# A change to a kernel

A Trainium2 kernel in raw Bass. Each change is traced through the code before it is run; then its result is given, and at the end why.

## The inputs

From the reference program:

~~~python
kernel_name = 'mk_xattn_ffn_d2_seqx_r8_8b6f01'
~~~

The reference program's inputs, by name, type and shape:

~~~text
x: float32 [4, 256, 512]
ctx_1024: float32 [4, 64, 128]
_lenS2: int32 [4]
mask_SxS2_ff0: float32 [256, 64]
L0_ffn_gate_q: int32 [1792, 512]
L0_ffn_gate_s: float32 [1792, 4]
L0_ffn_up_q: int32 [1792, 512]
L0_ffn_up_s: float32 [1792, 4]
L0_ffn_down_q: int32 [512, 1792]
L0_ffn_down_s: float32 [512, 14]
L1_xattn_L_sy: float32 [64, 64]
L1_xattn_L_gy_w: float32 [64, 128]
L1_xattn_L_gy_b: float32 [64]
L1_xattn_L_yy_w: float32 [512, 64]
L1_xattn_L_yy_b: float32 [512]
L1_xattn_L_ys: float32 [256, 512]
L1_xattn_L_ss: float32 [256, 64]
L1_xattn_L_gs_w: float32 [256, 128]
L1_xattn_L_gs_b: float32 [256]
L1_xattn_Wa_s: float32 [64, 64]
L1_xattn_Wa_h: float32 [64, 128]
L1_xattn_ba: float32 [64]
L1_xattn_conv_w: float32 [10, 1, 101]
L1_xattn_Wa_f: float32 [64, 10]
L1_xattn_va: float32 [64]
L1_ffn_gate_w: float32 [16, 512]
L1_ffn_u: float32 [896, 512]
L1_ffn_g: float32 [896, 512]
L1_ffn_d: float32 [512, 896]
~~~

## The kernel

This version passes the check below. Parts that the changes do not touch are left out, as marked.

~~~python
from contextlib import ExitStack
import numpy as np
import concourse.bass as bass
from concourse import mybir
ALU = mybir.AluOpType
ACT = mybir.ActivationFunctionType
F32 = mybir.dt.float32
F16 = mybir.dt.float16
BF16 = mybir.dt.bfloat16
I32 = mybir.dt.int32
U32 = mybir.dt.uint32
AX = mybir.AxisListType
P = 128
B, S, H = 4, 256, 512
T, D = 64, 128
NCH = 2
CL = S // NCH
KT = H // P
HEADS, HD = 32, 16
I0, IT0 = 1792, 14
NE, EI = 16, 56
I1, IT1 = NE * EI, NE * EI // P
WSCALE = 256.0
J = 64
KW = 101
FCH = 10
TH = T // 2
NF = T
BIG = 1.0e30
EPS = 1e-5
def shape_constants():
# ... lines 32 to 34 left out
    ker = np.zeros((3, P, KW))
# ... lines 36 to 50 left out
    fwd4 = np.tile(fwd.T, (B, 1))
# ... lines 52 to 54 left out
    return {
# ... lines 56 to 61 left out
        "c_iota": np.tile(np.arange(NE, dtype=f32), (P, 1)),
        "c_time": np.tile(np.arange(T, dtype=f32), (B, 1)),
        "c_time2": np.stack([np.tile(np.arange(TH), B), np.tile(np.arange(TH, T), B)]).astype(f32),
        "c_gatescale": np.stack([np.where(np.arange(P) < J, 1.0, 2.0), np.ones(P)], 1).astype(f32),
        "c_batchsel": (bm[None] == four).astype(f32),
        "c_half_batch": np.concatenate([np.repeat(np.eye(2), B, 1), np.tile(-2 * BIG * (np.arange(B)[None] != four), (1, 2))]).astype(f32),
    }
def build(nc, a, out):
    with ExitStack() as ctx:
        def sb(name, shape, dt=F32):
            return ctx.enter_context(nc.sbuf_tensor(name, shape, dt))
        def sem(name):
            return ctx.enter_context(nc.semaphore(name))
        x_sb = sb("x_sb", [P, NCH * B, H])
        xn = sb("xn", [P, 2, H])
        xT = sb("xT", [P, KT, B * CL])
        stats = sb("stats", [P, 2, 6])
        mv = sb("mv", [P, 2, 2])
# ... lines 80 to 82 left out
        krep = sb("krep", [P, KT, B, T])
# ... lines 84 to 91 left out
        interT = sb("interT", [P, IT0, B * CL])
        tanh_sb = sb("tanh_sb", [P, 2, 512])
        act_sb = sb("act_sb", [P, 2, 512])
        lys = sb("lys", [P, KT, 256])
        gbias = sb("gbias", [P, 2])
        gscale = sb("gscale", [P, 2])
        rin = sb("rin", [P, S, 8])
        ident = sb("ident", [P, P])
        identb = sb("identb", [P, P], BF16)
        ctxT = sb("ctxT", [P, 2, P])
        wahT = sb("wahT", [P, J])
        ba2 = sb("ba2", [P, 1])
        lgsT = sb("lgsT", [P, 256])
        lgyT = sb("lgyT", [P, J])
# ... lines 106 to 109 left out
        convw = sb("convw", [FCH, KW])
        wafT = sb("wafT", [FCH, J])
# ... lines 112 to 117 left out
        ker = sb("ker", [KW, 3, P])
        u_sb = sb("u_sb", [KW, J])
        uh = sb("uh", [P, 2, P])
        enc = sb("enc", [P, P])
        enc3 = sb("enc3", [P, 3, P], BF16)
        hg = sb("hg", [P, 2, 256])
        otmp = hg[:].rearrange("p h g -> p (h g)")
        hg3 = interT[:, 7:9, :].rearrange("p a n -> p (a n)").bitcast(BF16)[:, 0:1536].rearrange("p (j h g) -> p j h g", j=3, h=2)
        hy = sb("hy", [P, 2, J])
        onesb = sb("onesb", [P, P], BF16)
        lens = sb("lens", [B, 1], I32)
# ... lines 129 to 169 left out
        reuse = sscale[:].rearrange("p a b -> p (a b)")
        ahist = reuse[:, 0:S * 8].rearrange("p (l b) -> p l b", b=8)
        shist = reuse[0:J, S * 8:S * 12].rearrange("p (l b) -> p l b", b=B)
        uT = reuse[0:J + 1, S * 12:S * 12 + B * CL].rearrange("p (b l) -> p b l", b=B)
        rin_free = rin[:].rearrange("p l b -> p (l b)").rearrange("p (g n) -> p g n", g=4)
        scores = [interT[:, 0:4, :], rin_free]
        pT = [interT[:, 4:6, :], reuse[:, 0:1024].rearrange("p (i n) -> p i n", i=2)]
        xT_tile = [interT[:, 13, :].rearrange("p (k t) -> p k t", k=KT), reuse[:, 1024:1536].rearrange("p (k t) -> p k t", k=KT)]
        more = interT[:, 6:13, :].rearrange("p a n -> p (a n)").rearrange("p (i n) -> p i n", i=2)
        scales = [sscale[:, 0, :], sscale[:, 1, :], more[:, 0, :], more[:, 1, :]]
        ahist2 = ahist.rearrange("p (i two) b -> p i two b", two=2)
        shist2 = shist.rearrange("p (i two) b -> p i two b", two=2)
        rin2 = rin[:].rearrange("p (i two) b -> p i two b", two=2)
        bank = [ctx.enter_context(nc.psum_tensor(f"bank{i}", [P, 512], F32)) for i in range(8)]
        nw = KT * I0
        words = wbig[:].bitcast(F16).rearrange("p (n two) -> p two n", two=2)
        def in_tiles(ap, k):
            return ap.rearrange("p (k o) -> p k o", k=k)
        wg, wu, wd = [[in_tiles(words[:, part, lo:hi], k) for part in (1, 0)]
                      for lo, hi, k in ((0, nw, KT), (nw, 2 * nw, KT), (2 * nw, 2 * nw + IT0 * H, IT0))]
        x_part = [in_tiles(xT[:].rearrange("p k t -> p (k t)").bitcast(F16)[:, i * KT * B * CL:(i + 1) * KT * B * CL], KT) for i in range(2)]
# ... lines 191 to 213 left out
        SETUP = 25
        DPART = [(0, 3), (3, 6), (6, 9), (9, 12), (12, 14)]
        STEPS = 10
        def weight_slice(n):
            if n < 8:
                lo, size = n * I0, I0
            else:
                i0, i1 = DPART[n - 8]
                lo, size = 2 * nw + i0 * H, (i1 - i0) * H
            return (scales[n % 4][:, 0:size], wbig[:, lo:lo + size].bitcast(I32), words[:, 1, lo:lo + size], words[:, 0, lo:lo + size])
        def slices_at(k, g):
            if k == 0:
                return [0] if g == 3 else []
            return [4 * k - 3 + g] if k < B and g < 4 else []
        def scores_of(k):
            return scores[k % 2 if k < B else 1]
        def ln_of(k):
            return k if k < B else B + k
        def attention_bank(k, kind, n):
            if k < B:
                return bank[2 * kind + n % 2]
            return bank[(k + (0, 1, 1 + KT)[kind] + (n % 4)) % 2]
        def chunk_steps(c, tile_steps):
            tiles = [tile_steps(c * B + b) for b in range(B)]
            for b in range(B):
                for j in range(STEPS):
                    if c == 0 and b > 0 and j < STEPS // 2:
                        continue
                    next(tiles[b])
                    yield
                    if c == 0 and b + 1 < B and j >= STEPS // 2:
                        next(tiles[b + 1])
                        yield
# ... lines 247 to 302 left out
        def _(pool):
# ... lines 304 to 310 left out
            def rstd_of(n):
                pool.wait_ge(s["mv_ready"], n + 1)
                nc.gpsimd.tensor_scalar(vareps[:], mv[:, n % 2, 1:2], EPS, None, ALU.add).then_inc(s["vareps_ready"], 1)
                pool.wait_ge(s["vareps_ready"], n + 1)
                nc.gpsimd.tensor_tensor(rstd[:, n % 2, :], vareps[:], minus_half[:], ALU.pow).then_inc(s["rstd_ready"], 1)
            pool.wait_ge(s["attn_in"], 16 * 12)
            def low_part(n):
                product, _, high, low = weight_slice(n)
                pool.wait_ge(s["high_ready"], n + 1)
                nc.gpsimd.tensor_tensor(low, product, high, ALU.subtract).then_inc(s["low_ready"], 1)
            def key_block(k, kt):
                n = k * KT + kt
                if n >= 2:
                    pool.wait_ge(s["score_done"], n - 1)
                nc.gpsimd.tensor_tensor(
                    kbd[:, n % 2, :].rearrange("p (h t) -> p h t", h=8),
                    krep[:, kt, k % B, :].unsqueeze(1).broadcast_to([P, 8, T]),
                    headsel[:].unsqueeze(2).broadcast_to([P, 8, T]), ALU.mult).then_inc(s["kbd_ready"], 1)
            def attention(k):
                key_block(k, 0)
                key_block(k, 1)
                yield
                for kt in range(KT):
                    if kt + 2 < KT:
                        key_block(k, kt + 2)
                    if kt == 2 and k % B + 1 < B:
                        rstd_of(ln_of(k + 1))
                    yield
                for g in range(4):
                    for n in slices_at(k, g):
                        if n % 2 == 0:
                            low_part(n)
                    yield
                yield
# ... lines 345 to 347 left out
            for j in range(B, 2 * B):
                rstd_of(j)
            def hidden_low(base, other=None):
                for it in range(IT0):
                    n = base + it
                    if other is not None:
                        for _ in range(6 if it == 0 else 3):
                            next(other, None)
                    pool.wait_ge(s["ih_ready"], n + 1)
                    nc.gpsimd.tensor_tensor(i_part[1][:, it, :], act_sb[:, n % 2, :], i_part[0][:, it, :], ALU.subtract).then_inc(s["inter_done"], 1)
            rstd_of(2 * B)
            hidden_low(0, chunk_steps(1, attention))
            for j in range(3 * B, 5 * B):
                rstd_of(j)
            hidden_low(IT0)
            for j in range(5 * B, 6 * B):
                rstd_of(j)
            pool.wait_ge(s["setup_in"], 16 * SETUP)
            nc.gpsimd.tensor_scalar(lssT[:, 0:J], lssT[:, 0:J], 0.5, None, ALU.mult)
            nc.gpsimd.tensor_scalar(lssT[:, 2 * J:4 * J], lssT[:, 2 * J:4 * J], 0.5, None, ALU.mult)
            nc.gpsimd.tensor_scalar(lsyT[:], lsyT[:], 0.5, None, ALU.mult)
            nc.gpsimd.tensor_scalar(wasT[:], wasT[:], 0.5, None, ALU.mult)
            nc.gpsimd.tensor_scalar(lgsT[:, J:2 * J], lgsT[:, J:2 * J], 2.0, None, ALU.mult).then_inc(s["scale_ready"], 1)
            nc.gpsimd.memset(xs[:], 0.0)
            nc.gpsimd.memset(s2[:], 0.0).then_inc(s["s_ready"], 1)
# ... lines 373 to 383 left out
            nc.gpsimd.tensor_copy(vae[J:P, 1, :], va2[J:P, 0:1].broadcast_to([J, B])).then_inc(s["setup_v"], 1)
            pool.wait_ge(s["setup_v"], 1)
            nc.gpsimd.tensor_copy(identb[:], ident[:]).then_inc(s["hist_done"], 4)
            with pool.Fori(0, S // 2) as i:
                for par in range(2):
                    l = i * 2 + par
                    pool.wait_ge(s["s_ready"], l + 1)
# ... lines 391 to 398 left out
        def _(dve):
            chain = [0]
            def link(ins):
                chain[0] += 1
                ins.then_inc(s["chain"], 1)
                dve.wait_ge(s["chain"], chain[0])
            def layernorm(n, k):
                if n >= 2:
                    dve.wait_ge(s["tr_done"], n - 1)
                q = n % 2
                link(nc.vector.bn_stats(stats[:, q, :], x_sb[:, k, :]))
                nc.vector.bn_aggr(mv[:, q, :], stats[:, q, :]).then_inc(s["mv_ready"], 1)
                dve.wait_ge(s["rstd_ready"], n + 1)
                nc.vector.tensor_scalar(xn[:, q, :], x_sb[:, k, :], mv[:, q, 0:1], rstd[:, q, 0:1],
                                        ALU.subtract, ALU.mult).then_inc(s["ln_ready"], 1)
            def dequantise(n):
                product, integers, _, _ = weight_slice(n)
                dve.wait_ge(w_in[min(n // 4, 2)], 16)
                dve.wait_ge(w_sc[n % 4], 16 * (n // 4 + 1))
                nc.vector.scalar_tensor_tensor(product, integers, WSCALE, product, ALU.mult, ALU.mult).then_inc(s["product_ready"], 1)
            def low_part(n):
                product, _, high, low = weight_slice(n)
                dve.wait_ge(s["high_ready"], n + 1)
                nc.vector.tensor_tensor(low, product, high, ALU.subtract).then_inc(s["low_odd"], 1)
            def input_low(n, b):
                dve.wait_ge(s["xT_ready"], n + 1)
                nc.vector.tensor_tensor(x_part[1][:, :, b * CL:(b + 1) * CL], bank[n % 2][:].rearrange("p (k t) -> p k t", k=KT),
                                        x_part[0][:, :, b * CL:(b + 1) * CL], ALU.subtract).then_inc(s["xl_ready"], 1)
            def attention(k):
                c, b = divmod(k, B)
                sc = scores_of(k)
                yield
                for kt in range(KT):
                    n = k * KT + kt
                    dve.wait_ge(s["score_done"], n + 1)
                    before = k - (2 if c == 0 else 1)
                    if kt == 0 and before >= 0:
                        dve.wait_ge(s["pt_done"], 4 * (before + 1))
                    v = sc[:, kt, :].rearrange("p (h t) -> p h t", h=8)
                    link(nc.vector.scalar_tensor_tensor(
                        v, attention_bank(k, 1, n)[:].rearrange("p (h t) -> p h t", h=8), 0.25,
                        mask_sb[:, c:c + 1, :].broadcast_to([P, 8, T]), ALU.mult, ALU.add))
                    sc_max = smax[:, kt * 8:(kt + 1) * 8]
                    link(nc.vector.tensor_reduce(sc_max, v, AX.X, ALU.max))
                    nc.vector.tensor_tensor(v, v, sc_max.unsqueeze(2).broadcast_to([P, 8, T]), ALU.subtract).then_inc(s["sub_done"], 1)
                    if kt == 2 and b + 1 < B:
                        layernorm(ln_of(k + 1), k + 1)
                    yield
                for g in range(4):
                    for n in slices_at(k, g):
                        dequantise(n)
                        if n >= 2 and n % 2 == 0:
                            low_part(n - 1)
                    yield
                dve.wait_ge(s["av_part"], 4 * (k + 1))
                for h in range(2):
                    o = bank[6 + h][:, 0:272].rearrange("p (h e) -> p h e", e=17)
                    r = rsum[:, 16 * h:16 * h + 16]
                    link(nc.vector.reciprocal(r.unsqueeze(2), o[:, :, 16:17]))
                    link(nc.vector.tensor_tensor(otmp[:, 256 * h:256 * h + 256].rearrange("p (h d) -> p h d", d=HD), o[:, :, 0:HD],
                                                 r.unsqueeze(2).broadcast_to([P, 16, HD]), ALU.mult))
                nc.vector.tensor_tensor(x_sb[:, k, :], x_sb[:, k, :], otmp, ALU.add).then_inc(s["attn_done"], 1)
                dve.wait_ge(s["attn_done"], k + 1)
                yield
            def swiglu(base, tiles, expert_weights, other=None):
                for it in range(tiles):
                    n = base + it
                    if other is not None:
                        for _ in range(3):
                            next(other, None)
                    dve.wait_ge(s["th_done"], n + 1)
                    q = n % 2
                    if n >= 2:
                        dve.wait_ge(s["inter_done"], n - 1)
                    link(nc.vector.scalar_tensor_tensor(act_sb[:, q, :], tanh_sb[:, q, :], 1.0, bank[2 + q][:], ALU.add, ALU.mult))
                    if expert_weights:
                        link(nc.vector.scalar_tensor_tensor(act_sb[:, q, :], act_sb[:, q, :], 0.5, bank[4 + q][:], ALU.mult, ALU.mult))
                        nc.vector.tensor_tensor(interT[:, it, :], act_sb[:, q, :], bank[q][:], ALU.mult).then_inc(s["inter_done"], 1)
                    else:
                        nc.vector.scalar_tensor_tensor(act_sb[:, q, :], act_sb[:, q, :], 0.5 / WSCALE ** 2, bank[4 + q][:],
                                                       ALU.mult, ALU.mult).then_inc(s["act_ready"], 1)
            added = [0]
            def add_residual(k, bk, ready, count, scale=1.0):
                dve.wait_ge(ready, count)
                added[0] += 1
                nc.vector.scalar_tensor_tensor(x_sb[:, k, :], bk[:], scale, x_sb[:, k, :], ALU.mult, ALU.add).then_inc(s["x_added"], 1)
                dve.wait_ge(s["x_added"], added[0])
            dve.wait_ge(x_in[0], 16)
            layernorm(0, 0)
# ... lines 488 to 494 left out
            dve.wait_ge(x_in[1], 16)
            layernorm(ln_of(B), B)
            swiglu(0, IT0, False, chunk_steps(1, attention))
            for b in range(B):
                add_residual(b, bank[6 + b % 2], s["down_done"], b + 1, 1 / WSCALE)
                layernorm(3 * B + b, b)
            for b in range(B):
                layernorm(4 * B + b, B + b)
                if b > 0:
                    input_low(4 * B + b - 1, b - 1)
            input_low(5 * B - 1, B - 1)
            swiglu(IT0, IT0, False)
            for b in range(B):
                add_residual(B + b, bank[6 + b % 2], s["down_done"], B + b + 1, 1 / WSCALE)
                layernorm(5 * B + b, B + b)
            dve.wait_ge(s["setup_in"], 16 * SETUP)
            nc.vector.tensor_copy(lensf[:], lens[:])
            link(nc.vector.tensor_copy(lens2f[:], lens2[:]))
# ... lines 513 to 517 left out
            nc.vector.tensor_copy(etr[:], etr_f[:])
            nc.vector.tensor_copy(bsel[:], bsel_f[:]).then_inc(s["mask_ready"], 1)
            def in_parts(dst, src):
                for j in range(3):
                    link(nc.vector.tensor_copy(dst[:, j], src))
                    if j < 2:
                        link(nc.vector.tensor_tensor(src, src, dst[:, j], ALU.subtract))
            dve.wait_ge(s["scale_ready"], 1)
            in_parts(lss3[:], lssT[:])
            dve.wait_ge(s["setup_v"], 1)
            in_parts(vae3[:], vae[:].rearrange("p h b -> p (h b)"))
            dve.wait_ge(s["setup_cp"], 2)
            in_parts(enc3[:], enc[:])
            in_parts(hg3, hg[:])
            nc.vector.tensor_copy(mv[0:1, 0, 0:1], mv[0:1, 0, 1:2]).then_inc(s["part_ready"], 1)
            def by_half(ap):
                return ap.rearrange("p (o b) -> p o b", o=2)
            with dve.Fori(0, S // 2) as i:
                for par in range(2):
# ... lines 537 to 539 left out
                    dve.wait_ge(s["th_full"], l + 1)
                    nc.vector.tensor_tensor(th_lo, th, th_hi, ALU.subtract).then_inc(s["th_lo_ready"], 1)
                    dve.wait_ge(s["eb_done"], l + 1)
                    nc.vector.tensor_reduce(nmx[:], bank[2][:, 0:T], AX.X, ALU.max, negate=True).then_inc(s["mx_ready"], 1)
                    dve.wait_ge(s["ex_ready"], l + 1)
                    nc.vector.tensor_tensor(el[:], ex[:, par, :], eh[:], ALU.subtract).then_inc(s["el_ready"], 1)
                    dve.wait_ge(s["sum_done"], l + 1)
                    nc.vector.reciprocal(rinv[:, par, :], bank[5][:, 8:12]).then_inc(s["rinv_ready"], 1)
# ... lines 548 to 551 left out
                    def spread(h):
                        return nc.vector.tensor_tensor(qv[:, h, :, :], inv[:].unsqueeze(1).broadcast_to([P, B, TH]),
                                                       ahn[:, 4 * h:4 * h + 4].unsqueeze(2).broadcast_to([P, B, TH]), ALU.mult)
# ... lines 555 to 601 left out
        def _(act):
            def copy_xT(n, b):
                act.wait_ge(s["tr_done"], n + 1)
                dst = x_part[0] if n // B in (1, 4) else xT
                nc.scalar.activation(dst[:, :, b * CL:(b + 1) * CL], bank[n % 2][:].rearrange("p (k t) -> p k t", k=KT), ACT.Copy).then_inc(s["xT_ready"], 1)
            def attention(k):
                c, b = divmod(k, B)
                n = ln_of(k)
                act.wait_ge(s["tr_done"], n + 1)
                if b > 0:
                    act.wait_ge(s["score_done"], KT * k)
                nc.scalar.activation(xT_tile[c],
                                     attention_bank(k, 0, n)[:].rearrange("p (k t) -> p k t", k=KT), ACT.Copy).then_inc(s["xT_ready"], 1)
                yield
                sc = scores_of(k)
                for kt in range(KT):
                    act.wait_ge(s["sub_done"], k * KT + kt + 1)
                    nc.scalar.activation(sc[:, kt, :], sc[:, kt, :], ACT.Exp).then_inc(s["exp_done"], 1)
                    yield
                for g in range(4):
                    n = 4 * k + g
                    act.wait_ge(s["pt_done"], n + 1)
                    if n >= 2:
                        act.wait_ge(s["av_part"], n - 1)
                    nc.scalar.activation(pT[c][:, n % 2, :], attention_bank(k, 2, n)[:], ACT.Copy).then_inc(s["pt_copied"], 1)
                    for n in slices_at(k, g):
                        product, _, high, _ = weight_slice(n)
                        act.wait_ge(s["product_ready"], n + 1)
                        nc.scalar.activation(high, product, ACT.Copy).then_inc(s["high_ready"], 1)
                    yield
                yield
            def hidden_high(n, it):
                act.wait_ge(s["act_ready"], n + 1)
                nc.scalar.activation(i_part[0][:, it, :], act_sb[:, n % 2, :], ACT.Copy).then_inc(s["ih_ready"], 1)
            def tanh_gate(base, tiles, other=None):
                first = tiles == IT0
                for it in range(tiles):
                    n = base + it
                    if other is not None:
                        for _ in range(3):
                            next(other, None)
                    act.wait_ge(s["gu_done"], n + 1)
                    if n >= 2:
                        act.wait_ge(s["act_ready"] if n < 2 * IT0 else s["inter_done"], n - 1)
                    nc.scalar.activation(tanh_sb[:, n % 2, :], bank[2 + n % 2][:], ACT.Tanh,
                                         scale=0.5 / WSCALE if first else 0.5).then_inc(s["th_done"], 1)
                    if first and it > 0:
                        hidden_high(n - 1, it - 1)
                if first:
                    hidden_high(base + tiles - 1, tiles - 1)
            for _ in chunk_steps(0, attention):
                pass
            for c in range(NCH):
                for b in range(B):
                    copy_xT(B + 3 * B * c + b, b)
                tanh_gate(c * IT0, IT0, chunk_steps(1, attention) if c == 0 else None)
                for b in range(B):
                    copy_xT((3 + 2 * c) * B + b, b)
                if c == 0:
                    act.wait_ge(s["rec_in"], 48)
                    for gp in range(2):
                        last = nc.scalar.activation(gbias[:, gp:gp + 1], gbias[:, gp:gp + 1], ACT.Copy, scale=gscale[:, gp:gp + 1])
                    last.then_inc(s["achain"], 1)
                    act.wait_ge(s["achain"], 1)
                for gp in range(2):
                    act.wait_ge(s["rec_done"], 2 * c + gp + 1)
                    nc.scalar.activation(rin[:, c * CL:(c + 1) * CL, gp * 4:gp * 4 + 4].rearrange("p l b -> p b l"),
                                         bank[4 + gp][:].rearrange("p (b l) -> p b l", b=B), ACT.Identity,
                                         bias=gbias[:, gp:gp + 1], scale=gscale[:, gp:gp + 1]).then_inc(s["rin_ready"], 1)
            act.wait_ge(s["setup_mm"], 1)
            act.wait_ge(s["setup_in"], 16 * SETUP)
            nc.scalar.activation(u_sb[:], bank[0][0:KW, 0:J], ACT.Copy).then_inc(s["setup_cp"], 1)
            act.wait_ge(s["setup_mm"], 2)
            nc.scalar.activation(enc[:], bank[1][:, 0:P], ACT.Identity, bias=ba2[:, 0:1])
            nc.scalar.activation(hg[:], bank[2][:].rearrange("p (h g) -> p h g", h=2), ACT.Copy)
            nc.scalar.activation(hy[:], bank[3][:, 0:P].rearrange("p (h g) -> p h g", h=2), ACT.Copy)
            nc.scalar.activation(uh[:], bank[4][:, 0:256].rearrange("p (h g) -> p h g", h=2), ACT.Copy).then_inc(s["setup_cp"], 1)
            with act.Fori(0, S // 2) as i:
                for par in range(2):
                    l = i * 2 + par
                    act.wait_ge(s["pre_done"], l + 1)
                    nc.scalar.activation(th_hi, bank[par][:, 0:P], ACT.Tanh).then_inc(s["th_s"], 1)
                    nc.scalar.activation(th, bank[par][:, 0:P], ACT.Tanh).then_inc(s["th_full"], 1)
                    act.wait_ge(s["et_done"], l + 1)
                    act.wait_ge(s["mx_ready"], l + 1)
                    nc.scalar.activation(eh[:], bank[3][:, 0:8], ACT.Exp, bias=nmx[:, 0:1]).then_inc(s["eh_ready"], 1)
                    nc.scalar.activation(ex[:, par, :], bank[3][:, 0:8], ACT.Exp, bias=nmx[:, 0:1]).then_inc(s["ex_ready"], 1)
                    act.wait_ge(s["g_ready"], l + 1)
                    nc.scalar.activation(xs[:, par, 4:12], gat[J:P, :], ACT.Tanh, scale=0.5)
                    nc.scalar.activation(tfi[:], gat[0:J, :], ACT.Tanh, scale=0.5).then_inc(s["tg_ready"], 1)
                    act.wait_ge(s["c_ready"], l + 1)
                    nc.scalar.activation(tc_sb[:], xs[:, 1 - par, 0:4], ACT.Tanh, scale=0.5).then_inc(s["tc_ready"], 1)
            act.wait_ge(s["fin_in"], 48)
            for c in range(NCH):
                act.wait_ge(s["y_done"], c + 1)
                if c > 0:
                    act.wait_ge(s["yy_done"], B * c)
                nc.scalar.activation(uT[0:J, :, :], bank[4][0:J, :].rearrange("p (l b) -> p b l", b=B),
                                     ACT.Tanh, bias=bgy[:, 0:1]).then_inc(s["u_ready"], 1)
# ... lines 701 to 713 left out
        def _(pe):
            mm = nc.tensor.matmul
            def transposes(n):
                pe.wait_ge(s["ln_ready"], n + 1)
                if n >= 2:
                    pe.wait_ge(s["xT_ready"], n - 1)
                for kt in range(KT):
                    last = nc.tensor.transpose(bank[n % 2][:, kt * P:(kt + 1) * P], xn[:, n % 2, kt * P:(kt + 1) * P], ident[:])
                last.then_inc(s["tr_done"], 1)
            def attention(k):
                c, b = divmod(k, B)
                n_ln = ln_of(k)
                pe.wait_ge(s["ln_ready"], n_ln + 1)
                if n_ln >= 2:
                    pe.wait_ge(s["xT_ready"], n_ln - 1)
                for kt in range(KT):
                    last = nc.tensor.transpose(attention_bank(k, 0, n_ln)[:, kt * P:(kt + 1) * P], xn[:, n_ln % 2, kt * P:(kt + 1) * P], ident[:])
                last.then_inc(s["tr_done"], 1)
                yield
                pe.wait_ge(s["xT_ready"], n_ln + 1)
                for kt in range(KT):
                    n = k * KT + kt
                    pe.wait_ge(s["kbd_ready"], n + 1)
                    if n >= 2:
                        pe.wait_ge(s["sub_done"], n - 1)
                    mm(attention_bank(k, 1, n)[:], xT_tile[c][:, kt, :], kbd[:, n % 2, :],
                       start=True, stop=True).then_inc(s["score_done"], 1)
                    yield
                sc = scores_of(k)
                for g in range(5):
                    if g < 4:
                        n = 4 * k + g
                        pe.wait_ge(s["exp_done"], n + 1)
                        if c == 1 and g < 2:
                            pe.wait_ge(s["sub_done"], KT * k + 3 + g)
                        if n >= 2:
                            pe.wait_ge(s["pt_copied"], n - 1)
                        for j in range(4):
                            last = nc.tensor.transpose(attention_bank(k, 2, n)[:, j * P:(j + 1) * P], sc[:, g, j * P:(j + 1) * P], ident[:])
                        last.then_inc(s["pt_done"], 1)
                    if g >= 1:
                        n = 4 * k + g - 1
                        pe.wait_ge(s["pt_copied"], n + 1)
                        if g == 1 and k > 0:
                            pe.wait_ge(s["attn_done"], k)
                        for j in range(4):
                            p = 4 * (g - 1) + j
                            last = mm(bank[6 + p // 8][:, (p % 8) * 34:(p % 8) * 34 + 34], pT[c][:, n % 2, j * P:(j + 1) * P],
                                      vbd[:, b, p // 2, :], start=True, stop=True)
                        last.then_inc(s["av_part"], 1)
                    yield
            def first_gate_up(base, other=None):
                for it in range(IT0):
                    n = base + it
                    if n >= 2:
                        pe.wait_ge(s["act_ready"], n - 1)
                    for w, bk in ((wg, bank[2 + n % 2]), (wu, bank[4 + n % 2])):
                        for kt in range(KT):
                            for wi, xi in ((0, 0), (1, 0), (0, 1)):
                                last = mm(bk[:], w[wi][:, kt, it * P:(it + 1) * P], x_part[xi][:, kt, :],
                                          start=(kt == 0 and wi + xi == 0), stop=(kt == KT - 1 and xi == 1))
                            if other is not None and (w is wg and kt in (0, 3) or w is wu and kt == 1):
                                next(other, None)
                    last.then_inc(s["gu_done"], 1)
            def first_down(c):
                for b in range(B):
                    if b == 0:
                        pe.wait_ge(s["inter_done"], (c + 1) * IT0)
                    if b >= 2:
                        pe.wait_ge(s["x_added"], c * B + b - 1)
                    for it in range(IT0):
                        for ii, wi in ((0, 0), (0, 1), (1, 0)):
                            last = mm(bank[6 + b % 2][:], i_part[ii][:, it, b * CL:(b + 1) * CL], wd[wi][:, it, :],
                                      start=(it == 0 and ii + wi == 0), stop=(it == IT0 - 1 and ii == 1))
                    last.then_inc(s["down_done"], 1)
            def gate_up(base, tiles, g, u, weights):
                for it in range(tiles):
                    n = base + it
                    if n >= 2:
                        pe.wait_ge(s["inter_done"], n - 1)
                    if weights:
                        mm(bank[n % 2][:], expert[:, it * P:(it + 1) * P], wT[:], start=True, stop=True)
                    for w, bk in ((g, bank[2 + n % 2]), (u, bank[4 + n % 2])):
                        for kt in range(KT):
                            last = mm(bk[:], w[:, kt, it * P:(it + 1) * P], xT[:, kt, :], start=(kt == 0), stop=(kt == KT - 1))
                    last.then_inc(s["gu_done"], 1)
            def down(base_inter, tiles, w, base_add):
                for b in range(B):
                    if b == 0:
                        pe.wait_ge(s["inter_done"], base_inter + tiles)
                    if b >= 2:
                        pe.wait_ge(s["x_added"], base_add + b - 1)
                    for it in range(tiles):
                        last = mm(bank[6 + b % 2][:], interT[:, it, b * CL:(b + 1) * CL], w[:, it, :], start=(it == 0), stop=(it == tiles - 1))
                    last.then_inc(s["down_done"], 1)
            pe.wait_ge(s["attn_in"], 16 * 12)
            for _ in chunk_steps(0, attention):
                pass
            for c in range(NCH):
                for b in range(B):
                    if b >= 2:
                        pe.wait_ge(s["xl_ready"], B * c + b - 1)
                    transposes(B + 3 * B * c + b)
                if c == 0:
                    pe.wait_ge(s["low_ready"], 4)
                    pe.wait_ge(s["low_odd"], 4)
                pe.wait_ge(s["xl_ready"], B * (c + 1))
                first_gate_up(c * IT0, chunk_steps(1, attention) if c == 0 else None)
                if c == 0:
                    pe.wait_ge(s["low_ready"], 7)
                    pe.wait_ge(s["low_odd"], 6)
                first_down(c)
                for b in range(B):
                    transposes((3 + 2 * c) * B + b)
                pe.wait_ge(s["xT_ready"], (4 + 2 * c) * B)
                if c == 0:
                    pe.wait_ge(s["rec_in"], 48)
                for gp in range(2):
                    for kt in range(KT):
                        last = mm(bank[4 + gp][:], lys[:, kt, gp * P:(gp + 1) * P], xT[:, kt, :], start=(kt == 0), stop=(kt == KT - 1))
                    last.then_inc(s["rec_done"], 1)
            pe.wait_ge(s["setup_in"], 16 * SETUP)
            pe.wait_ge(s["scale_ready"], 1)
            pe.wait_ge(s["setup_v"], 1)
            pe.wait_ge(s["mask_ready"], 1)
            pe.wait_ge(s["rin_ready"], 4)
            mm(bank[0][0:KW, 0:J], convw[:], wafT[:], start=True, stop=True).then_inc(s["setup_mm"], 1)
            for h in range(2):
                mm(bank[1][h * J:(h + 1) * J, 0:P], wahT[:], ctxT[:, h, :], start=True, stop=True)
                mm(bank[2][:, h * 256:(h + 1) * 256], ctxT[:, h, :], lgsT[:], start=True, stop=True)
                mm(bank[3][:, h * J:(h + 1) * J], ctxT[:, h, :], lgyT[:], start=True, stop=True)
            pe.wait_ge(s["setup_cp"], 1)
            for hi in range(2):
                for ho in range(2):
                    last = mm(bank[4][:, hi * P + ho * J:hi * P + ho * J + J], ker[:, hi - ho + 1, :], u_sb[:], start=True, stop=True)
            last.then_inc(s["setup_mm"], 1)
            pe.wait_ge(s["part_ready"], 1)
            pe.wait_ge(s["hist_done"], 4)
            def masks():
                mm(bank[2][:, 0:T], bsel[:], maskb[:], start=True, stop=False, skip_group_check=True)
                mm(bank[3][:, 0:8], etl[:], etr[:], start=True, stop=False, skip_group_check=True)
            def context_part(par):
                for j in range(3):
                    mm(bank[par][:, 0:P], identb[:], enc3[:, j, :], start=(j == 0), stop=False, skip_group_check=True)
            masks()
            context_part(0)
            with pe.Fori(0, S // 2) as i:
                for par in range(2):
                    l = i * 2 + par
                    pe.wait_ge(s["s_ready"], l + 1)
                    mm(bank[par][:, 0:P], wasT[:], s2[:, par, :].unsqueeze(2).broadcast_to([J, B, TH]),
                       start=False, stop=True, skip_group_check=True).then_inc(s["pre_done"], 1)
                    pe.wait_ge(s["sl_ready"], l + 1)
                    for gp in range(2):
# ... lines 868 to 884 left out
                    def gates(parts, e, first, final):
                        for gp in range(2):
                            for j in parts:
                                for h in range(2):
                                    ins = mm(bank[4][:, 4 * gp:4 * gp + 4], hg3[:, j, h, gp * P:(gp + 1) * P], e[:, 4 * h:4 * h + 4],
                                             start=(first and gp == 0 and j == 0 and h == 0), stop=final, skip_group_check=True)
                        return ins
# ... lines 892 to 940 left out
def kernel(**inputs):
# ... lines 942 to 947 left out
    krep = np.repeat(kT[:, None], 4, 1).reshape(KT, P, B, T).transpose(1, 0, 2, 3)
# ... lines 949 to 966 left out
    aps = {k[2:]: nc.dram_tensor(k, v.shape, mybir.dt.from_np(v.dtype), kind="ExternalInput").ap() for k, v in arrays.items()}
    out = nc.dram_tensor("d_out", (B, S, H), F32, kind="ExternalOutput").ap()
# ... lines 969 to 972 left out
~~~

## The check

Each version is built for the chip and then run in the instruction-level simulator with its race detector on. The run must end, and the outputs must be finite and agree with the reference within bounds. A version can fail by a data race, a semaphore race, a deadlock, NaN or inf, wrong values, a read of memory that it has not written, or a refusal by the build. The simulator fills memory that was never written with NaN and refuses most reads of bytes that still belong to an earlier tile.

## Change 1, to the kernel above

~~~diff
--- before.py
+++ after.py
@@ -122,7 +122,7 @@
         enc3 = sb("enc3", [P, 3, P], BF16)
         hg = sb("hg", [P, 2, 256])
         otmp = hg[:].rearrange("p h g -> p (h g)")
-        hg3 = interT[:, 7:9, :].rearrange("p a n -> p (a n)").bitcast(BF16)[:, 0:1536].rearrange("p (j h g) -> p j h g", j=3, h=2)
+        hg3 = krep[:, 1:KT, :, :].rearrange("p k b t -> p (k b t)").bitcast(BF16).rearrange("p (j h g) -> p j h g", j=3, h=2)
         hy = sb("hy", [P, 2, J])
         onesb = sb("onesb", [P, P], BF16)
         lens = sb("lens", [B, 1], I32)
@@ -171,10 +171,13 @@
         ahist = reuse[:, 0:S * 8].rearrange("p (l b) -> p l b", b=8)
         shist = reuse[0:J, S * 8:S * 12].rearrange("p (l b) -> p l b", b=B)
         uT = reuse[0:J + 1, S * 12:S * 12 + B * CL].rearrange("p (b l) -> p b l", b=B)
+        def in_tiles(ap, k):
+            return ap.rearrange("p (k o) -> p k o", k=k)
         rin_free = rin[:].rearrange("p l b -> p (l b)").rearrange("p (g n) -> p g n", g=4)
         scores = [interT[:, 0:4, :], rin_free]
         pT = [interT[:, 4:6, :], reuse[:, 0:1024].rearrange("p (i n) -> p i n", i=2)]
         xT_tile = [interT[:, 13, :].rearrange("p (k t) -> p k t", k=KT), reuse[:, 1024:1536].rearrange("p (k t) -> p k t", k=KT)]
+        xT_rec = [in_tiles(reuse[:, 512 * i:512 * (i + 1)], KT) for i in range(2)]
         more = interT[:, 6:13, :].rearrange("p a n -> p (a n)").rearrange("p (i n) -> p i n", i=2)
         scales = [sscale[:, 0, :], sscale[:, 1, :], more[:, 0, :], more[:, 1, :]]
         ahist2 = ahist.rearrange("p (i two) b -> p i two b", two=2)
@@ -183,8 +186,6 @@
         bank = [ctx.enter_context(nc.psum_tensor(f"bank{i}", [P, 512], F32)) for i in range(8)]
         nw = KT * I0
         words = wbig[:].bitcast(F16).rearrange("p (n two) -> p two n", two=2)
-        def in_tiles(ap, k):
-            return ap.rearrange("p (k o) -> p k o", k=k)
         wg, wu, wd = [[in_tiles(words[:, part, lo:hi], k) for part in (1, 0)]
                       for lo, hi, k in ((0, nw, KT), (nw, 2 * nw, KT), (2 * nw, 2 * nw + IT0 * H, IT0))]
         x_part = [in_tiles(xT[:].rearrange("p k t -> p (k t)").bitcast(F16)[:, i * KT * B * CL:(i + 1) * KT * B * CL], KT) for i in range(2)]
@@ -359,9 +360,6 @@
             hidden_low(0, chunk_steps(1, attention))
             for j in range(3 * B, 5 * B):
                 rstd_of(j)
-            hidden_low(IT0)
-            for j in range(5 * B, 6 * B):
-                rstd_of(j)
             pool.wait_ge(s["setup_in"], 16 * SETUP)
             nc.gpsimd.tensor_scalar(lssT[:, 0:J], lssT[:, 0:J], 0.5, None, ALU.mult)
             nc.gpsimd.tensor_scalar(lssT[:, 2 * J:4 * J], lssT[:, 2 * J:4 * J], 0.5, None, ALU.mult)
@@ -384,6 +382,9 @@
             nc.gpsimd.tensor_copy(vae[J:P, 1, :], va2[J:P, 0:1].broadcast_to([J, B])).then_inc(s["setup_v"], 1)
             pool.wait_ge(s["setup_v"], 1)
             nc.gpsimd.tensor_copy(identb[:], ident[:]).then_inc(s["hist_done"], 4)
+            hidden_low(IT0)
+            for j in range(5 * B, 6 * B):
+                rstd_of(j)
             with pool.Fori(0, S // 2) as i:
                 for par in range(2):
                     l = i * 2 + par
@@ -495,18 +496,17 @@
             dve.wait_ge(x_in[1], 16)
             layernorm(ln_of(B), B)
             swiglu(0, IT0, False, chunk_steps(1, attention))
+            layernorm(3 * B, B)
+            for b in range(1, B):
+                layernorm(3 * B + b, B + b)
+                if b < B - 1:
+                    input_low(3 * B + b - 1, b - 1)
             for b in range(B):
                 add_residual(b, bank[6 + b % 2], s["down_done"], b + 1, 1 / WSCALE)
-                layernorm(3 * B + b, b)
+                if b < 2:
+                    input_low(3 * B + 2 + b, 2 + b)
             for b in range(B):
-                layernorm(4 * B + b, B + b)
-                if b > 0:
-                    input_low(4 * B + b - 1, b - 1)
-            input_low(5 * B - 1, B - 1)
-            swiglu(IT0, IT0, False)
-            for b in range(B):
-                add_residual(B + b, bank[6 + b % 2], s["down_done"], B + b + 1, 1 / WSCALE)
-                layernorm(5 * B + b, B + b)
+                layernorm(4 * B + b, b)
             dve.wait_ge(s["setup_in"], 16 * SETUP)
             nc.vector.tensor_copy(lensf[:], lens[:])
             link(nc.vector.tensor_copy(lens2f[:], lens2[:]))
@@ -518,18 +518,25 @@
             nc.vector.tensor_copy(etr[:], etr_f[:])
             nc.vector.tensor_copy(bsel[:], bsel_f[:]).then_inc(s["mask_ready"], 1)
             def in_parts(dst, src):
-                for j in range(3):
+                for j in range(2):
                     link(nc.vector.tensor_copy(dst[:, j], src))
-                    if j < 2:
-                        link(nc.vector.tensor_tensor(src, src, dst[:, j], ALU.subtract))
+                    link(nc.vector.tensor_tensor(src, src, dst[:, j], ALU.subtract))
+                nc.vector.tensor_copy(dst[:, 2], src).then_inc(s["part_ready"], 1)
+            def context_parts():
+                for _ in range(3 * (IT0 - 4)):
+                    yield
+                dve.wait_ge(s["setup_cp"], 2)
+                in_parts(enc3[:], enc[:])
+                in_parts(hg3, hg[:])
+                yield
             dve.wait_ge(s["scale_ready"], 1)
             in_parts(lss3[:], lssT[:])
             dve.wait_ge(s["setup_v"], 1)
             in_parts(vae3[:], vae[:].rearrange("p h b -> p (h b)"))
-            dve.wait_ge(s["setup_cp"], 2)
-            in_parts(enc3[:], enc[:])
-            in_parts(hg3, hg[:])
-            nc.vector.tensor_copy(mv[0:1, 0, 0:1], mv[0:1, 0, 1:2]).then_inc(s["part_ready"], 1)
+            swiglu(IT0, IT0, False, context_parts())
+            for b in range(B):
+                add_residual(B + b, bank[6 + b % 2], s["down_done"], B + b + 1, 1 / WSCALE)
+                layernorm(5 * B + b, B + b)
             def by_half(ap):
                 return ap.rearrange("p (o b) -> p o b", o=2)
             with dve.Fori(0, S // 2) as i:
@@ -602,7 +609,7 @@
         def _(act):
             def copy_xT(n, b):
                 act.wait_ge(s["tr_done"], n + 1)
-                dst = x_part[0] if n // B in (1, 4) else xT
+                dst = x_part[0] if n // B in (1, 3) else xT
                 nc.scalar.activation(dst[:, :, b * CL:(b + 1) * CL], bank[n % 2][:].rearrange("p (k t) -> p k t", k=KT), ACT.Copy).then_inc(s["xT_ready"], 1)
             def attention(k):
                 c, b = divmod(k, B)
@@ -651,31 +658,50 @@
                     hidden_high(base + tiles - 1, tiles - 1)
             for _ in chunk_steps(0, attention):
                 pass
-            for c in range(NCH):
+            def gates_input(c, b):
+                k = c * B + b
+                n = 4 * B + k
+                act.wait_ge(s["tr_done"], n + 1)
+                if k >= 2:
+                    act.wait_ge(s["rec_done"], k - 1)
+                nc.scalar.activation(xT_rec[k % 2], bank[n % 2][:].rearrange("p (k t) -> p k t", k=KT), ACT.Copy).then_inc(s["xT_ready"], 1)
+                yield
+                act.wait_ge(s["rec_done"], k + 1)
+                for gp in range(2):
+                    last = nc.scalar.activation(rin[:, c * CL:(c + 1) * CL, gp * B + b:gp * B + b + 1],
+                                                bank[(6 if c == 0 else 2) + b % 2][:, gp * CL:(gp + 1) * CL].unsqueeze(2), ACT.Identity,
+                                                bias=gbias[:, gp:gp + 1], scale=gscale[:, gp:gp + 1])
+                last.then_inc(s["rin_ready"], 1)
+                yield
+            def between():
                 for b in range(B):
-                    copy_xT(B + 3 * B * c + b, b)
-                tanh_gate(c * IT0, IT0, chunk_steps(1, attention) if c == 0 else None)
-                for b in range(B):
-                    copy_xT((3 + 2 * c) * B + b, b)
-                if c == 0:
-                    act.wait_ge(s["rec_in"], 48)
-                    for gp in range(2):
-                        last = nc.scalar.activation(gbias[:, gp:gp + 1], gbias[:, gp:gp + 1], ACT.Copy, scale=gscale[:, gp:gp + 1])
-                    last.then_inc(s["achain"], 1)
-                    act.wait_ge(s["achain"], 1)
-                for gp in range(2):
-                    act.wait_ge(s["rec_done"], 2 * c + gp + 1)
-                    nc.scalar.activation(rin[:, c * CL:(c + 1) * CL, gp * 4:gp * 4 + 4].rearrange("p l b -> p b l"),
-                                         bank[4 + gp][:].rearrange("p (b l) -> p b l", b=B), ACT.Identity,
-                                         bias=gbias[:, gp:gp + 1], scale=gscale[:, gp:gp + 1]).then_inc(s["rin_ready"], 1)
-            act.wait_ge(s["setup_mm"], 1)
-            act.wait_ge(s["setup_in"], 16 * SETUP)
-            nc.scalar.activation(u_sb[:], bank[0][0:KW, 0:J], ACT.Copy).then_inc(s["setup_cp"], 1)
-            act.wait_ge(s["setup_mm"], 2)
-            nc.scalar.activation(enc[:], bank[1][:, 0:P], ACT.Identity, bias=ba2[:, 0:1])
-            nc.scalar.activation(hg[:], bank[2][:].rearrange("p (h g) -> p h g", h=2), ACT.Copy)
-            nc.scalar.activation(hy[:], bank[3][:, 0:P].rearrange("p (h g) -> p h g", h=2), ACT.Copy)
-            nc.scalar.activation(uh[:], bank[4][:, 0:256].rearrange("p (h g) -> p h g", h=2), ACT.Copy).then_inc(s["setup_cp"], 1)
+                    yield from gates_input(0, b)
+                act.wait_ge(s["setup_mm"], 1)
+                act.wait_ge(s["setup_in"], 16 * SETUP)
+                nc.scalar.activation(u_sb[:], bank[7][0:KW, 0:J], ACT.Copy)
+                nc.scalar.activation(enc[:], bank[7][:, J:J + P], ACT.Identity, bias=ba2[:, 0:1])
+                nc.scalar.activation(hy[:], bank[7][:, J + P:J + 2 * P].rearrange("p (h g) -> p h g", h=2), ACT.Copy)
+                nc.scalar.activation(hg[:], bank[6][:].rearrange("p (h g) -> p h g", h=2), ACT.Copy).then_inc(s["setup_cp"], 1)
+                yield
+                act.wait_ge(s["setup_mm"], 2)
+                nc.scalar.activation(uh[:], bank[6][:, 0:256].rearrange("p (h g) -> p h g", h=2), ACT.Copy).then_inc(s["setup_cp"], 1)
+                yield
+            for _ in chunk_steps(0, attention):
+                pass
+            for b in range(B):
+                copy_xT(B + b, b)
+            tanh_gate(0, IT0, chunk_steps(1, attention))
+            for b in range(B):
+                copy_xT(3 * B + b, b)
+            act.wait_ge(s["rec_in"], 48)
+            for gp in range(2):
+                last = nc.scalar.activation(gbias[:, gp:gp + 1], gbias[:, gp:gp + 1], ACT.Copy, scale=gscale[:, gp:gp + 1])
+            last.then_inc(s["achain"], 1)
+            act.wait_ge(s["achain"], 1)
+            tanh_gate(IT0, IT0, between())
+            for b in range(B):
+                for _ in gates_input(1, b):
+                    pass
             with act.Fori(0, S // 2) as i:
                 for par in range(2):
                     l = i * 2 + par
@@ -775,7 +801,7 @@
                             if other is not None and (w is wg and kt in (0, 3) or w is wu and kt == 1):
                                 next(other, None)
                     last.then_inc(s["gu_done"], 1)
-            def first_down(c):
+            def first_down(c, after):
                 for b in range(B):
                     if b == 0:
                         pe.wait_ge(s["inter_done"], (c + 1) * IT0)
@@ -786,6 +812,46 @@
                             last = mm(bank[6 + b % 2][:], i_part[ii][:, it, b * CL:(b + 1) * CL], wd[wi][:, it, :],
                                       start=(it == 0 and ii + wi == 0), stop=(it == IT0 - 1 and ii == 1))
                     last.then_inc(s["down_done"], 1)
+                    after(b)
+            def input_transposes(n, b):
+                if b >= 2:
+                    pe.wait_ge(s["xl_ready"], B * (n // B // 2) + b - 1)
+                transposes(n)
+            def gates_input(c, b):
+                k = c * B + b
+                transposes(4 * B + k)
+                yield
+                pe.wait_ge(s["xT_ready"], 4 * B + k + 1)
+                if c == 0 and b == 0:
+                    pe.wait_ge(s["rec_in"], 48)
+                    pe.wait_ge(s["x_added"], B)
+                if b >= 2:
+                    pe.wait_ge(s["rin_ready"], k - 1)
+                for gp in range(2):
+                    for kt in range(KT):
+                        last = mm(bank[(6 if c == 0 else 2) + b % 2][:, gp * CL:(gp + 1) * CL], lys[:, kt, gp * P:(gp + 1) * P],
+                                  xT_rec[k % 2][:, kt, :], start=(kt == 0), stop=(kt == KT - 1))
+                last.then_inc(s["rec_done"], 1)
+                yield
+            def between():
+                for b in range(B):
+                    yield from gates_input(0, b)
+                pe.wait_ge(s["setup_in"], 16 * SETUP)
+                pe.wait_ge(s["scale_ready"], 1)
+                pe.wait_ge(s["rin_ready"], B)
+                mm(bank[7][0:KW, 0:J], convw[:], wafT[:], start=True, stop=True)
+                for h in range(2):
+                    mm(bank[7][h * J:(h + 1) * J, J:J + P], wahT[:], ctxT[:, h, :], start=True, stop=True)
+                    mm(bank[7][:, J + P + h * J:J + P + (h + 1) * J], ctxT[:, h, :], lgyT[:], start=True, stop=True)
+                    last = mm(bank[6][:, h * 256:(h + 1) * 256], ctxT[:, h, :], lgsT[:], start=True, stop=True)
+                last.then_inc(s["setup_mm"], 1)
+                yield
+                pe.wait_ge(s["setup_cp"], 1)
+                for hi in range(2):
+                    for ho in range(2):
+                        last = mm(bank[6][:, hi * P + ho * J:hi * P + ho * J + J], ker[:, hi - ho + 1, :], u_sb[:], start=True, stop=True)
+                last.then_inc(s["setup_mm"], 1)
+                yield
             def gate_up(base, tiles, g, u, weights):
                 for it in range(tiles):
                     n = base + it
@@ -809,45 +875,31 @@
             pe.wait_ge(s["attn_in"], 16 * 12)
             for _ in chunk_steps(0, attention):
                 pass
-            for c in range(NCH):
-                for b in range(B):
-                    if b >= 2:
-                        pe.wait_ge(s["xl_ready"], B * c + b - 1)
-                    transposes(B + 3 * B * c + b)
-                if c == 0:
-                    pe.wait_ge(s["low_ready"], 4)
-                    pe.wait_ge(s["low_odd"], 4)
-                pe.wait_ge(s["xl_ready"], B * (c + 1))
-                first_gate_up(c * IT0, chunk_steps(1, attention) if c == 0 else None)
-                if c == 0:
-                    pe.wait_ge(s["low_ready"], 7)
-                    pe.wait_ge(s["low_odd"], 6)
-                first_down(c)
-                for b in range(B):
-                    transposes((3 + 2 * c) * B + b)
-                pe.wait_ge(s["xT_ready"], (4 + 2 * c) * B)
-                if c == 0:
-                    pe.wait_ge(s["rec_in"], 48)
-                for gp in range(2):
-                    for kt in range(KT):
-                        last = mm(bank[4 + gp][:], lys[:, kt, gp * P:(gp + 1) * P], xT[:, kt, :], start=(kt == 0), stop=(kt == KT - 1))
-                    last.then_inc(s["rec_done"], 1)
-            pe.wait_ge(s["setup_in"], 16 * SETUP)
-            pe.wait_ge(s["scale_ready"], 1)
+            for b in range(B):
+                input_transposes(B + b, b)
+            pe.wait_ge(s["low_ready"], 4)
+            pe.wait_ge(s["low_odd"], 4)
+            pe.wait_ge(s["xl_ready"], B)
+            first_gate_up(0, chunk_steps(1, attention))
+            pe.wait_ge(s["low_ready"], 7)
+            pe.wait_ge(s["low_odd"], 6)
+            def next_input(b):
+                if b < 2:
+                    for j in (2 * b, 2 * b + 1):
+                        input_transposes(3 * B + j, j)
+            first_down(0, next_input)
+            pe.wait_ge(s["xl_ready"], 2 * B)
+            first_gate_up(IT0, between())
+            pe.wait_ge(s["setup_cp"], 2)
+            def last_gates(b):
+                for j in ([b - 1] if b >= 1 else []) + ([b] if b == B - 1 else []):
+                    for _ in gates_input(1, j):
+                        pass
+            first_down(1, last_gates)
             pe.wait_ge(s["setup_v"], 1)
             pe.wait_ge(s["mask_ready"], 1)
-            pe.wait_ge(s["rin_ready"], 4)
-            mm(bank[0][0:KW, 0:J], convw[:], wafT[:], start=True, stop=True).then_inc(s["setup_mm"], 1)
-            for h in range(2):
-                mm(bank[1][h * J:(h + 1) * J, 0:P], wahT[:], ctxT[:, h, :], start=True, stop=True)
-                mm(bank[2][:, h * 256:(h + 1) * 256], ctxT[:, h, :], lgsT[:], start=True, stop=True)
-                mm(bank[3][:, h * J:(h + 1) * J], ctxT[:, h, :], lgyT[:], start=True, stop=True)
-            pe.wait_ge(s["setup_cp"], 1)
-            for hi in range(2):
-                for ho in range(2):
-                    last = mm(bank[4][:, hi * P + ho * J:hi * P + ho * J + J], ker[:, hi - ho + 1, :], u_sb[:], start=True, stop=True)
-            last.then_inc(s["setup_mm"], 1)
-            pe.wait_ge(s["part_ready"], 1)
+            pe.wait_ge(s["rin_ready"], 2 * B)
+            pe.wait_ge(s["part_ready"], 4)
             pe.wait_ge(s["hist_done"], 4)
             def masks():
                 mm(bank[2][:, 0:T], bsel[:], maskb[:], start=True, stop=False, skip_group_check=True)
~~~

### Trace

1. Diff, in order.
- `hg3` moves from `interT[:, 7:9]` to `krep[:, 1:KT]`.
- `in_tiles` is defined earlier; `xT_rec` is two 512-column tiles in `reuse[:, 0:1024]`.
- Pool: setup moves ahead of `hidden_low(IT0)` and `rstd_of(20..23)`.
- DVE: layernorms 12..15 now serve `x_sb[4..7]` and 16..19 serve `x_sb[0..3]`. `in_parts` increments `part_ready`, and `context_parts` is fed to `swiglu(IT0, ...)`.
- ACT: `copy_xT` picks `x_part[0]` for n // B in (1, 3). The `for c` loop is replaced by `gates_input`, `between` and a straight sequence.
- PE: `first_down(c, after)`, `input_transposes`, `gates_input` and `between` are added. Setup matmuls move to banks 6 and 7. Final waits become `rin_ready` 8 and `part_ready` 4.

2. `hg3` size. `krep[:, 1:4]` holds 3·4·64 = 768 fp32, or 1536 bf16 = 3·2·256. The shape fits. Is krep still being read? Its last printed reader is Pool's `key_block`, and DVE waits on `setup_v`, which Pool raises after chunk 1's attention. Closed for the printed uses. Lines 80 to 82, 84 to 91 and 129 to 169, which could alias other buffers, are left out.

3. LN numbering. DVE runs layernorm(12,4) and (13,5), input_low(12,0), layernorm(14,6), input_low(13,1), layernorm(15,7). layernorm(15) needs `tr_done` >= 14. PE runs transposes 12 and 13 after down b=0, giving 14. input_transposes(14,2) waits for `xl_ready` >= 4·(14//4//2)+1 = 5, and input_low(12) is the fifth. No cycle. input_low(14) and (15) follow residuals 0 and 1, reaching `xl_ready` 8 for the PE wait.

4. The `between` handshake, at three `next` calls per tile. PE: transposes(16), gates k=0, transposes(17); then k=1, transposes(18), k=2; then transposes(19), k=3, setup group; then the `ker` group at it=3. ACT has the matching ten steps before its `gu_done` waits. At n=16 PE needs `act_ready` >= 15. That needs DVE past `scale_ready` and `setup_v`, which Pool raises after rstd_of(19). layernorm(19) needs `tr_done` 18, given by PE's third step. No printed cycle. Pool's lines 373 to 383 and the DMA queues' waits are left out.

5. Banks 6 and 7 in `between`. `pe.wait_ge(s["x_added"], B)` orders PE after the four residual reads. k=2 waits for `rin_ready` 1 and k=3 for 2. The setup group waits for 4 and the `ker` group for `setup_cp` 1, raised by the `hg` copy. Columns in bank 7 are 0:64, 64:192 and 192:320, disjoint, each group a single matmul. In `gates_input` the two groups of a bank run one after the other, so the second `start` harms no open sum.

6. Chunk 1 gates. Banks 2 and 3 are free once `inter_done` reached 28. last_gates(1) runs transposes(20) after down b=1, while DVE does residual 4 and layernorm(20). down b=2 needs `x_added` 5. This progresses to `rin_ready` 8. The rin operand `[P, 128, 1]` matches `unsqueeze(2)`.

7. `part_ready`: four `in_parts` calls (lss3, vae3, enc3, hg3) give 4, as PE waits. `context_parts` yields 30 times, then works in tile 10, after `setup_cp` 2. Closed.

8. ACT's sequence, read with its context lines. The unchanged context keeps `for _ in chunk_steps(0, attention):` / `pass` directly before the new `def gates_input(c, b):`. After `between` the diff adds the same two lines again: `+            for _ in chunk_steps(0, attention):` / `+                pass`. Neither copy is removed. `chunk_steps` builds fresh generators at each call, so does ACT execute chunk 0's attention twice? Yes. PE's diff keeps only one copy, and DVE's and Pool's chunk 0 calls are not altered.

9. Does any wait hold the second pass until partners supply data? For k=0: `tr_done` >= 1, `sub_done` >= 1..4, `pt_done` >= 1..4 and `av_part` >= 1, 2 are all met by the first pass. For k=3: `tr_done` >= 4, `score_done` >= 12, `sub_done` >= 16, `pt_done` >= 16 and `product_ready` up to 13 are also met. Every wait is stale, so nothing blocks and this is no deadlock at this point.

10. What the replay touches. The first replayed instruction copies `attention_bank(0, 0, 0)` = `bank[0]` into `xT_tile[0]`. After its single chunk 0 attention PE runs input_transposes(4,0), writing bank[0], gated by `ln_ready` >= 5 and `xT_ready` >= 3. The first pass already left `xT_ready` at 4. Nothing orders PE's write of bank[0] against ACT's replayed read, in either direction: ACT's wait is only `tr_done` >= 1. transposes(5) on bank[1] stands likewise against the replay of k=1. The Trainium skill's PSUM page says two engines on one bank and quadrant must be kept apart by a semaphore, or the hardware reports a collision.

11. Further effects. The replay adds 4 to `xT_ready`, so 5 is reached by a replayed copy and `input_low(4, 0)`, waiting for `xT_ready` >= 5, can read `x_part[0]` before copy_xT(4) fills it. The replay applies Exp again to `interT[:, 0:4]`, and repeats the `high` copies from product slices while Pool and DVE read `high` for their low parts. The added `exp_done` and `pt_copied` counts release chunk 1's PE waits early: PE's `exp_done` >= 17 is met by the replay, so transposes of `rin_free` are no longer ordered after its Exp. These are data races again, with wrong values behind them.

12. Could a semaphore race be reported instead? The surplus increments come from the same ACT queue that makes the proper ones, so the counts rise in one order; the fault is that they stand for the wrong events. The unordered bank accesses come first in program time, at the first replayed instruction.

13. Weighing. The rearranged pipeline of steps 2 to 7 holds on the printed lines. The duplicated ACT attention pass does not: its first copy from bank[0] is unordered with PE's transposes(4), on every schedule. Wrong values or a stall would come later. The forecast is that the race detector stops this version with a data race on a PSUM bank or on a buffer of the replayed pass.

Verdict before the run: it fails with a data race (chance of passing: 4 in 100).

### Result

The version failed with a data race.

~~~text
RaceCondition: Single-core race (core 0)
WRITE(interT) without proper synchronization with prior op READ(interT) which is PE instruction #153, but this WRITE is only synchronized with PE instructions through #152.
Prior Instruction I-2571 :  PE Matmult wait:S[s_pt_copied]>=15 out=[dt.float32@bank7_set:[[512, 128], [1, 34]]] in=[dt.float32@vbd_set+952:[[1088, 128], [1, 34]], dt.float32@interT_set+2048:[[7168, 128], [1, 128]]] start_tensor_calc=True stop_tensor_calc=True tile_size=(128, 128) tile_position=(0, 0) 
Current Instruction I-1787 : ACT Activation wait:S[s_pt_done]>=1 out=[dt.float32@interT_set+2048:[[7168, 128], [1, 512]]] in=[dt.float32@bank4_set:[[512, 128], [1, 512]], 0, 1, 0] func=ActivationFunctionType.Copy  update:S[s_pt_copied]++1
~~~

## Trying a fix

Step 8: ACT runs chunk 0's attention twice. The replayed n = 0 copy, I-1787 (`s_pt_done` >= 1), overwrites `pT[0]` at `interT` offset 2048, which PE's I-2571 (`s_pt_copied` >= 15, n = 14) still reads. One loop must go; the second stands alone.

~~~diff
--- before.py
+++ after.py
@@ -687,6 +687,4 @@
                 nc.scalar.activation(uh[:], bank[6][:, 0:256].rearrange("p (h g) -> p h g", h=2), ACT.Copy).then_inc(s["setup_cp"], 1)
                 yield
-            for _ in chunk_steps(0, attention):
-                pass
             for b in range(B):
                 copy_xT(B + b, b)
~~~

With one pass left, ACT's `xT_ready`, `exp_done`, `pt_copied` and `high_ready` again match what the partners count, and no stale wait admits a write. The printed handshakes of `between`, `last_gates` and `part_ready` close. The remaining risk is what the first fault hid: left-out DMA waits before `setup_in`, or buffers that alias those of the setup now moved ahead of chunk 1's hidden layer. A pass is more likely than not. Chance of passing: 83 in 100.

The patched version passed the check.

The run confirms that ACT's second chunk 0 loop was the fault, and it shows no second fault behind it in the simulator; the patched version was not run on a chip. The patch cures the fault: the stale copies are gone rather than hidden behind added waits. It gives up no overlap and no part of the change. The forecast's doubts about left-out DMA waits and aliases were guesses, and the run did not bear them out.

## Why change 1 failed

The deciding rule comes from the message and the code: a slot's rewrite must be ordered after its last read. ACT's strongest pass-one waits, `pt_done` >= 16 and `av_part` >= 14, do not cover the last two products. Before the change chunk 1 copied into `pT[1]`, in `reuse`.

A chip would be harmed (not run): the first surplus `xT_ready` count lets `input_low(4, 0)`, whose call stands in left-out lines, read bank0 and `x_part[0]` before `copy_xT(4)`.

The trace in hindsight. The forecast was right. Step 8 decided it, and step 9 correctly found every replayed wait already met.

Step 12 is wrong to settle on the bank accesses in "The unordered bank accesses come first in program time": the message names the replay's rewrite of `pT[0]` against a PE product, a pair that step 11 does not list and whose PE read is issued before `input_transposes(4, 0)`. The bank[0] pair is unordered in the code, as steps 10 and 13 say, but the message does not report it. The patched version has neither this pair nor step 11's early counts.

In the simulator the doubts of steps 2 and 4 about left-out lines did not come true.

To carry over. When a loop is unrolled and its helpers are moved in a diff, read the context lines too and count how often each engine runs each shared pass; a replayed pass finds its old `wait_ge` counts already met, so it can rewrite slots that another engine still reads.
